# A change to a kernel

A Trainium2 kernel in raw Bass. Each change is traced through the code before it is run; then its result is given, and at the end why.

## The inputs

From the reference program:

~~~python
kernel_name = 'mk_xattn_ffn_d1_seqx_r4_f78b94'
~~~

The reference program's inputs, by name, type and shape:

~~~text
x: float32 [4, 512, 256]
ctx_1024: float32 [4, 1024, 256]
mask_BxS2_ik0: int32 [4, 1024]
L0_xattn_w_q: float32 [256, 256]
L0_xattn_w_k: float32 [256, 256]
L0_xattn_w_v: float32 [256, 256]
L0_xattn_w_o: float32 [256, 256]
L0_ffn_ln1_weight: float32 [256]
L0_ffn_ln1_bias: float32 [256]
L0_ffn_ln2_weight: float32 [256]
L0_ffn_ln2_bias: float32 [256]
L0_ffn_qkv_weight: float32 [384, 256]
L0_ffn_proj_weight: float32 [256, 256]
L0_ffn_router_weight: float32 [8, 256]
L0_ffn_moe_w1: float32 [8, 256, 512]
L0_ffn_moe_w2: float32 [8, 512, 256]
~~~

## The kernel

This version passes the check below. Parts that the changes do not touch are left out, as marked.

~~~python
import numpy as np
import collections
import concourse.bass as bass
from concourse import mybir
from contextlib import ExitStack
F32 = mybir.dt.float32
F32R = mybir.dt.float32r
BF16 = mybir.dt.bfloat16
I32 = mybir.dt.int32
U32 = mybir.dt.uint32
ALU = mybir.AluOpType
ACT = mybir.ActivationFunctionType
AX = mybir.AxisListType
P = 128
B, SQ, SK, D = 4, 512, 1024, 256
H, DK = 16, 16
KC = D // P
QT, KT = SQ // P, SK // P
# ... lines 19 to 22 left out
UNITS = 2 * B
QUADS = 2 * UNITS
GROUPS = QUADS * KT
# ... lines 26 to 29 left out
LEAD = 3
GROUP_COST = 2.3
JOB_COST = {"q": 1.4, "k": 1.4, "v": 1.4, "oP": 1.4, "xT": 1.0, "oT": 1.0, "out": 0.5}
def attention_order():
    def maxes(quad):
        return [("max", quad, hp, qt, kh) for hp in range(2) for qt in range(QT) for kh in range(2)] + [("nm", quad), ("mxt", quad)]
    before = [("rate", 0), ("xn", 0), ("w", "q"), ("c", 0, 1), ("w", "k"), ("mask", 0), ("xT", 0), ("k", 0, 1, 0), ("k", 0, 1, 1), ("rope", 0, 1), ("c", 0, 0),
              ("q", 0, 0), ("q", 0, 1), ("rope", 0, 2), ("k", 0, 0, 0), ("k", 0, 0, 1), ("rope", 0, 0), ("w", "v"), ("w", "o")]
    before += [("v", 0, g, n) for g in range(2) for n in range(2)]
    before += [("rate", 1), ("c", 1, 0), ("k", 1, 0, 0), ("k", 1, 0, 1), ("rope", 1, 0), ("c", 1, 1)] + maxes(0)[:16]
    before += [("k", 1, 1, 0), *maxes(0)[16:], ("k", 1, 1, 1), ("rope", 1, 1)]
    timed = []
    for t in range(1, B):
        g = 32 * (t - 1)
        timed += [(g + 5.8, ("xn", t)), (g + 7, ("xT", t)), (g + 8.5, ("q", t, 0)), (g + 10, ("q", t, 1)), (g + 10, ("rope", t, 2))]
        timed += [(g + x, ("v", t, n // 2, n % 2)) for n, x in enumerate((11.5, 13.5, 15, 16.5))]
    for t in range(2, B):
        g = 32 * (t - 2)
        timed += [(g + 14.5, ("c", t, 0)), (g + 17.5, ("c", t, 1))]
        timed += [(g + x, ("k", t, n // 2, n % 2)) for n, x in enumerate((18.5, 21, 23.5, 26))] + [(g + 21, ("rope", t, 0)), (g + 26, ("rope", t, 1))]
    for quad in range(QUADS - 1):
        timed.append((8 * quad + 9.3, ("out", quad)))
    for b in range(B - 1):
        g = 32 * b + 32
        timed += [(g + 2.2, ("oT", b)), (g + 3.5, ("oP", b, 0)), (g + 5.5, ("oP", b, 1))]
    lengths = [GROUP_COST + sum(JOB_COST.get(j[0], 0) for t, j in timed if int(t) == g) for g in range(GROUPS)]
    begins = [sum(lengths[:g]) for g in range(GROUPS + 1)]
    def when(g):
        return begins[int(g)] + (g - int(g)) * lengths[int(g)]
    def place(time):
        g = next(g for g in range(GROUPS) if begins[g + 1] > time)
        return g + (time - begins[g]) / lengths[g]
    for quad in range(1, QUADS):
        first, last = when(max(8 * (quad - 1) - LEAD, 0)), when(8 * quad - LEAD)
        todo = maxes(quad)
        timed += [(place(first + (last - first) * n / (len(todo) - 1)), j) for n, j in enumerate(todo[:-1])] + [(place(last) + 0.6, todo[-1])]
    timed.sort(key=lambda x: x[0])
    def steps_of(g):
        here = [j for t, j in timed if int(t) == g]
        tops, rest = [[j for j in here if (j[0] in ("max", "nm")) == is_max] for is_max in (True, False)]
# ... lines 70 to 91 stand in the diff
    order, index, before, group_steps, after = attention_order()
    def sb(name, shape, dt=F32):
        return ctx.enter_context(nc.sbuf_tensor(name, shape, dt))
    def sem(name):
        return ctx.enter_context(nc.semaphore(name))
    w_hi = {w: sb(f"w{w}_hi", [P, KC, D], F32R) for w in "qkvo"}
    w_lo = {w: sb(f"w{w}_lo", [P, KC, D], F32R) for w in "qkvo"}
    tab = sb("tab", [P, 2, 2, 512])
# ... lines 100 to 119 left out
    mxp, tiny = sb("mxp", [8, SQ]), sb("tiny", [P, 1])
# ... lines 121 to 129 left out
    attn = sb("attn", [P, QT, D])
# ... lines 131 to 145 left out
    turned_out = [sem(f"turned_out{i}") for i in range(3)]
    values_prepared, filled = sem("values_prepared"), sem("filled")
    var_set, std_set = sem("var_set"), sem("std_set")
    dve_step, pool_step = sem("dve_step"), sem("pool_step")
    pe_done, dve_done, act_done, pool_done = sem("pe_done"), sem("dve_done"), sem("act_done"), sem("pool_done")
    score_ready, exp_done, pv_done, outT_set = sem("score_ready"), sem("exp_done"), sem("pv_done"), sem("outT_set")
    BY_DVE = {("rope", 0, 2), ("rope", 0, 0)}
# ... lines 153 to 159 stand in the diff
        return j[0] == "c" and j[1] > 0 or j in (("w", "v"), ("w", "o"))
    def on_dve(j):
        return j[0] in ("xn", "xT", "max", "nm", "out", "oT", "oP", "moments") or j in (("c", 0, 0), ("c", 0, 1)) or j in BY_DVE or (j[0] in ("q", "k") and turned_by_dve(j)) or (j[0] == "w" and not lo_by_pool(j))
    def on_pool(j):
        return lo_by_pool(j) or (j[0] == "rope" and j not in BY_DVE)
    def counted(mine):
        n, out = 0, {}
        for j in order:
# ... lines 168 to 172 left out
    def in_ring(j):
        return j[0] in ("q", "k", "v", "mxt", "score")
    ring = [j for j in before if in_ring(j)]
    for now in group_steps:
        ring += [("score", j) if what == "score" else j for what, j in now if what == "score" or what in ("begin", "job") and in_ring(j)]
    ring_no = {j: n for n, j in enumerate(ring)}
    wide_no = counted(lambda j: on_pe(j) and not in_ring(j))
    wide_jobs = list(wide_no)
    def by_pe(j):
        return pe_done, pe_no[j]
    def by_act(j):
        return act_done, act_no[j]
    def by_dve(j):
        return dve_done, dve_no[j]
    def by_pool(j):
        return pool_done, pool_no[j]
    def by_splitter(j):
        return by_pool(j) if lo_by_pool(j) else by_dve(j)
    def by_turner(j):
        return by_dve(j) if j in BY_DVE else by_pool(j)
    def slot_of(j):
        return narrow[ring_no[j] % 3][:, :] if in_ring(j) else wide[wide_no[j] % 2]
    def emptied(j):
        if j[0] == "score":
            return exp_done, j[1] + 1
        return by_act(j) if in_ring(j) and not (j[0] in ("q", "k") and turned_by_dve(j)) else by_dve(j)
# ... lines 199 to 205 stand in the diff
    in_sets = [j for j in blocks if j != ("rope", 0, 2)]
    def set_of(b, part):
        return 2 if (b, part) == (0, 2) else in_sets.index(("rope", b, part)) % 2
    def sets_stored(j):
        i = set_of(*j[1:])
        return turned_out[i], 48 * (1 if i == 2 else in_sets.index(j) // 2 + 1)
    def set_before(j):
        return in_sets[in_sets.index(j) - 2] if j in in_sets[2:] else None
    c_blocks = [(j[1], j[2]) for j in order if j[0] == "c" and j[1:] != (0, 0)]
    k_blocks = [j for j in blocks if j[2] < 2]
    def kept(j):
        n = k_blocks.index(j)
# ... lines 218 to 220 left out
    def _(sp):
# ... lines 222 to 224 left out
        def load_context(b, g):
            n = c_blocks.index((b, g))
# ... lines 227 to 229 left out
        def load_keep(b, g):
            n = k_blocks.index(("rope", b, g))
# ... lines 232 to 270 left out
        def load_max_rows(quad):
            u, h = quad // 2, 2 * (quad % 2)
            sp.wait_ge(*by_act(("mxt", quad)))
# ... lines 274 to 359 left out
    def _(pool):
        steps = [0]
# ... lines 362 to 364 left out
        def settle():
            pool.wait_ge(pool_step, steps[0])
# ... lines 367 to 376 left out
        for j in order:
            if not on_pool(j):
                continue
            if j[0] == "c":
                b, g = j[1:]
                pool.wait_ge(c_in, 16 * (c_blocks.index((b, g)) + 1))
# ... lines 383 to 386 left out
            elif j[0] == "w":
                pool.wait_ge(*by_act(j))
                lower(nc.gpsimd, w_lo[j[1]], wraw[j[1]], w_hi[j[1]]).then_inc(pool_done, 1)
            else:
                b, part = j[1:]
                pool.wait_ge(*by_act(("q", b, 1) if part == 2 else ("k", b, part, 1)))
# ... lines 393 to 425 left out
    def _(act):
# ... lines 427 to 430 left out
        act.dma_start(ident[:, :], io["ident"]).then_inc(ident_in, 16)
# ... lines 432 to 437 left out
        def job(j):
# ... lines 439 to 445 left out
            if kind == "w":
                act.wait_ge(w_in[j[1]], 16)
                nc.scalar.activation(w_hi[j[1]][:, :, :], wraw[j[1]], ACT.Copy).then_inc(act_done, 1)
                return
            act.wait_ge(*by_pe(j))
            slot = slot_of(j)
# ... lines 452 to 475 left out
            nc.scalar.activation(dst, src, ACT.Copy).then_inc(act_done, 1)
        def exponential(n):
# ... lines 478 to 480 left out
            nc.scalar.activation(probs[:, n % NP, :], narrow[ring_no["score", n] % 3][:, :], ACT.Exp, scale=DK ** -0.5).then_inc(exp_done, 1)
        def take_out(quad):
# ... lines 483 to 485 left out
            nc.scalar.activation(outT[:, :], values[:, :], ACT.Copy).then_inc(outT_set, 1)
# ... lines 487 to 509 left out
    def _(dve):
        steps = [0]
# ... lines 512 to 514 left out
        def settle():
            dve.wait_ge(dve_step, steps[0])
# ... lines 517 to 533 left out
        nc.vector.memset(values[:, :], 0.0).then_inc(values_prepared, 1)
        for j in order:
# ... lines 536 to 544 left out
            if on_pe(j):
                dve.wait_ge(*by_pe(j))
                slot = slot_of(j)
            if kind == "xn":
                b = j[1]
                if b == 1:
                    dve.wait_ge(*by_pe(("xT", 0)))
                elif b > 1:
                    dve.wait_ge(*by_pe(("oT", b - 2)))
# ... lines 554 to 556 left out
            elif kind == "moments":
                dve.wait_ge(*by_dve(("oP", B - 2, 1)))
# ... lines 559 to 564 left out
            elif kind == "w":
                dve.wait_ge(*by_act(j))
# ... lines 567 to 577 left out
            elif kind in ("xT", "oT"):
                dve.wait_ge(*by_act(j))
                last = nc.vector.tensor_tensor(xT_lo[:, :, :], slot[:, :, :], xT_hi[:, :, :].bitcast(F32), ALU.subtract)
            elif kind == "rope":
                b, part = j[1:]
                dve.wait_ge(*by_dve(("q", b, 1) if part == 2 else ("k", b, part, 1)))
# ... lines 584 to 602 left out
            elif kind == "nm":
                quad = j[1]
                dve.wait_ge(*by_dve(("max", quad, 1, QT - 1, 1)))
                step(nc.vector.tensor_reduce(nm[:, :, :, :], mx[quad % 2][:, :, :, :, :], axis=AX.X, op=ALU.max, negate=True))
                settle()
                if quad >= 2:
                    dve.wait_ge(*by_pe(("mxt", quad - 2)))
# ... lines 610 to 612 left out
            elif kind == "out":
                b, first = j[1] // 4, 64 * (j[1] % 4)
                if b > 0 and first == 0:
                    dve.wait_ge(*by_pe(("oT", b - 1)))
                if first == 0 and b + 1 < B:
                    dve.wait_ge(*by_pe(("xT", b + 1)))
                if j[1] > 0:
                    dve.wait_ge(*by_dve(("out", j[1] - 1)))
# ... lines 621 to 632 left out
    def _(pe):
# ... lines 634 to 646 left out
        def project_inputs(j):
            kind = j[0]
            if kind == "q" and j[2] == 0:
                pe.wait_ge(*by_dve(("xT", j[1])))
# ... lines 651 to 656 left out
            elif kind == "oP":
                pe.wait_ge(*by_dve(("oT", j[1])))
                pe.wait_ge(*by_splitter(("w", "o")))
        def project(j, halves):
            kind, slot = j[0], slot_of(j)
# ... lines 662 to 687 left out
        def job(j):
# ... lines 689 to 691 left out
            slot = slot_of(j)
            if slot_emptied(j):
                pe.wait_ge(*slot_emptied(j))
            if kind == "xT":
                pe.wait_ge(*by_dve(("xn", j[1])))
                for k in range(KC):
                    for t in range(QT):
                        last = nc.tensor.transpose(slot[:, k, P * t:P * t + P], xn[:, t, P * k:P * k + P], ident[:, :])
            elif kind in ("q", "k", "v", "oP"):
                project_inputs(j)
                last = project(j, (0, 1))
            elif kind == "max":
# ... lines 704 to 708 left out
                    pe.wait_ge(stack_in[u % 3], 64 * (u // 3 + 1))
                for i in (1, 0):
                    r = HALF * i
                    last = nc.tensor.matmul(slot[:, i, :], qst[u % 3][r:r + R_MAX, h, P * qt:P * qt + P],
                                            kst[u % 3][r:r + R_MAX, h, 512 * kh:512 * kh + 512], start=True, stop=True)
            elif kind == "mxt":
                pe.wait_ge(*by_dve(("nm", j[1])))
# ... lines 716 to 721 stand in the diff
                    last = nc.tensor.transpose(slot[:, 0, P * qt:P * qt + P], outT[:, P * qt:P * qt + P], ident[:, :])
            elif kind == "oT":
                pe.wait_ge(*by_dve(("out", 4 * j[1] + 3)))
                for k in range(KC):
                    for t in range(QT):
                        last = nc.tensor.transpose(slot[:, k, P * t:P * t + P], attn[:, t, P * k:P * k + P], ident[:, :])
            last.then_inc(pe_done, 1)
        def score(n):
# ... lines 730 to 734 left out
            if slot_emptied(("score", n)):
                pe.wait_ge(*slot_emptied(("score", n)))
            nc.tensor.matmul(narrow[ring_no["score", n] % 3][:, :], kst[u % 3][r:r + R_ALL, h, P * kt:P * kt + P],
                             qst[u % 3][r:r + R_ALL, h, :], start=True, stop=True).then_inc(score_ready, 1)
        def weigh(g):
# ... lines 740 to 743 left out
            if g % 32 == 0:
                pe.wait_ge(*by_act(("v", b, 1, 1)))
            if kt == 0 and g > 0:
                pe.wait_ge(outT_set, g // 8)
            for hq in range(4):
                h = 4 * (g // 8 % 4) + hq
                last = nc.tensor.matmul(values[32 * hq:32 * hq + DK + 1, :], vaug[b % 2][:, kt, h, :], probs[:, (4 * g + hq) % NP, :],
                                        start=kt == 0, stop=kt == KT - 1)
            last.then_inc(pv_done, 1)
        for j in before:
            job(j)
        for now in group_steps:
            for what, j in now:
                if what == "score":
                    score(j)
# ... lines 759 to 764 left out
                else:
                    job(j)
        weigh(GROUPS - 1)
        for j in after:
            job(j)
E_, F, EH = 8, 512, 4
FC = F // P
REP = H // EH
QKV = D + 2 * EH * DK
LEAST = -3.4028234663852886e38
TOKENS = B * SQ
TILES = 2 * TOKENS // P + E_ - 1
ROWS = (E_ - 1) * TOKENS + TILES * P
WIDE = D + 2
FAR = 1 << 24
def second_block_order():
    work = {"moments": ("DVE", 2.2), "root": ("ACT", 0.3), "again": ("DVE", 0.8), "rates": ("DVE", 0.8), "first": ("ACT", 2.1), "T": ("PE", 0.7), "Thi": ("ACT", 1.3), "Tlo": ("DVE", 0.7),
            "qkv": ("PE", 1.3), "qkvout": ("ACT", 0.5), "score": ("DVE", 2.0), "top": ("DVE", 0.9), "exps": ("ACT", 0.6), "shares": ("DVE", 1.4), "v0": ("ACT", 0.4), "mix": ("DVE", 1.2),
            "ao": ("PE", 1.6), "Ahi": ("ACT", 0.6), "Alo": ("DVE", 0.7), "keep": ("ACT", 2.1), "proj": ("PE", 1.0), "hadd": ("DVE", 0.7), "res": ("POOL", 1.0),
            "stats": ("DVE", 2.1), "rn": ("DVE", 0.4), "n2": ("ACT", 2.1), "twin": ("DVE", 0.8), "T2": ("PE", 0.7), "full2": ("ACT", 0.7), "router": ("PE", 1.3), "lsub": ("DVE", 0.5),
            "rexp": ("ACT", 0.4), "gates": ("DVE", 2.0), "rank": ("PE", 0.8), "place": ("DVE", 1.5), "scatter": ("POOL", 8.5)}
    needs = {("moments", 0): [], ("root", 0, 0): [("moments", 0)], ("again", 0): [("root", 0, 0)], ("root", 0, 1): [("again", 0)], ("rates", 0): [("root", 0, 1)]}
    def add(item, *after):
        needs[item] = [i for i in after if i[1] >= 0]
    for j in range(QT):
# ... lines 790 to 801 stand in the diff
            add(("qkvout", j, s), ("qkv", j, s), ("mix", j - 2, B - 1), ("v0", j - 2))
            if s > 0:
                add(("score", j, s), ("qkvout", j, s), ("qkvout", j, s - 1), ("ao", j - 1, s))
                add(("mix", j, s), ("shares", j), ("mix", j, s - 1) if s > 1 else ("mix", -1, s))
            add(("ao", j, s), ("mix", j, s) if s > 0 else ("v0", j), ("Alo", j - 1, KC - 1))
            add(("proj", j, s), ("Alo", j, KC - 1), ("hadd", j, 0) if s > 1 else ("hadd", j - 1, 1))
        for half in range(2):
            add(("hadd", j, half), ("proj", j, 2 * half + 1), ("keep", j))
        add(("v0", j), ("qkvout", j, 0), ("ao", j - 1, 0))
        add(("top", j), *(("score", j, s) for s in range(1, B)))
        add(("exps", j), ("top", j))
        add(("shares", j), ("exps", j))
        add(("res", j), ("hadd", j, 1), ("hadd", j, 0))
        add(("stats", j), ("hadd", j, 1), ("hadd", j, 0), ("rn", j - 1))
        add(("root", j, 2), ("stats", j))
        add(("rn", j), ("root", j, 2), ("n2", j - 1))
        add(("n2", j), ("rn", j), ("scatter", j - 2))
        add(("twin", j), ("n2", j))
        add(("router", j), ("full2", j, 0), ("full2", j, KC - 1), ("lsub", j - 1), ("place", j - 1))
        add(("lsub", j), ("router", j), ("place", j - 1))
# ... lines 822 to 824 left out
        add(("place", j), ("rank", j), ("twin", j))
        add(("scatter", j), ("place", j), ("scatter", j - 1))
    free, ended, order = collections.Counter(), {}, []
    while len(ended) < len(needs):
# ... lines 829 to 831 left out
        item = min(ready, key=lambda i: (begin(i), i[1]))
        engine, cost = work[item[0]]
        free[engine] = ended[item] = begin(item) + cost
        order.append((begin_of(ended, item, cost), item))
    return [item for _, item in sorted(order, key=lambda x: x[0])]
def begin_of(ended, item, cost):
    return ended[item] - cost
def second_block(nc, ctx, io, xt, wide, narrow, values, w1, w2, split_dram, ident, lncol, mv1, list_dram, out, table, keep, far, y_first, y_in):
    order = second_block_order()
    index = {item: n for n, item in enumerate(order)}
    (w1_hi, w1_lo), (w2_hi, w2_lo) = w1, w2
    def sb(name, shape, dt=F32):
        return ctx.enter_context(nc.sbuf_tensor(name, shape, dt))
    def sem(name):
        return ctx.enter_context(nc.semaphore(name))
    router, tiny = sb("router", [P, KC, E_]), sb("tiny2", [P, 3 * QT + 2])
# ... lines 848 to 863 left out
    full, full2 = sb("full", [P, KC, 512]), sb("full2", [P, KC, 512])
    yT_hi, yT_lo = w1_hi[:, E_ - 2, :, :], w1_lo[:, E_ - 2, :, :]
# ... lines 866 to 876 left out
    chosen, both = sb("chosen", [P, 2, B, E_]), sb("both", [P, B, E_], BF16)
# ... lines 878 to 883 left out
    before, farther, shorter = (prod[:, i:i + 2, :].rearrange("p s d -> p (s d)")[:, 0:TILES * (E_ - 1)].rearrange("p (n e) -> p n e", e=E_ - 1) for i in (0, 2, 4))
    stride, fewer = sb("stride", [P, E_ - 1]), sb("fewer", [P, E_ - 1])
    found, past = prod[:, 6, 0:3 * TILES].rearrange("p (r n) -> p r n", r=3), prod[:, 7, 0:TILES]
    T_bank, T2_bank = narrow[0:2]
    qkv_banks = [wide[0][:, i, 0:QKV] for i in range(2)]
    ao_banks = [wide[1][:, i, :] for i in range(2)]
    proj_bank = narrow[2]
    router_bank, rank_bank, total_bank = values[:, 0:B * E_], values[:, B * E_:2 * B * E_], values[:, 2 * B * E_:2 * B * E_ + E_]
    xv = xt[:, :, :].rearrange("p (s t) d -> p s t d", s=B)
    pe_done, act_done, dve_done = sem("pe_done2"), sem("act_done2"), sem("dve_done2")
    dve_step = sem("dve_step2")
# ... lines 895 to 897 left out
    scattered = [sem(f"scattered{j}") for j in range(QT)]
    table_set = sem("table_set")
    ON_PE = ("T", "qkv", "ao", "proj", "T2", "router", "rank")
    ON_ACT = ("root", "first", "Thi", "qkvout", "exps", "v0", "Ahi", "keep", "n2", "full2", "rexp")
    ON_DVE = ("moments", "again", "rates", "Tlo", "score", "top", "shares", "mix", "Alo", "hadd", "stats", "rn", "lsub", "gates", "place", "twin")
    def counted(kinds):
        n, out = 0, {}
        for item in order:
# ... lines 906 to 909 left out
    pe_no, act_no, dve_no = counted(ON_PE), counted(ON_ACT), counted(ON_DVE)
    def by_pe(*item):
        return pe_done, pe_no[item]
    def by_act(*item):
        return act_done, act_no[item]
    def by_dve(*item):
        return dve_done, dve_no[item]
    def shared(j, s, a):
# ... lines 918 to 923 stand in the diff
        return a.rearrange("p (g r d) -> p g r d", g=EH, r=REP)
    block = ctx.enter_context(nc.Block())
    @block.sync
    def _(sp):
        def load_expert(e):
            for i, (hi, lo) in enumerate((w1, w2)):
                for n, dst in enumerate((hi, lo)):
# ... lines 931 to 951 left out
        for j in range(QT):
            sp.wait_ge(scattered[j], 16 * 8)
        for n in range(EARLY):
            sp.dma_start(y_first[:, n, :].bitcast(U32), list_dram[bass.ds(starts[n], P), :]).then_inc(y_in[n], 16)
# ... lines 956 to 958 left out
    def _(pool):
        sum_rows = out.rearrange("(s t p) d -> t p s d", s=B, p=P)
        for item in order:
            if item[0] == "res":
                j = item[1]
                pool.wait_ge(*by_dve("hadd", j, 0))
                pool.wait_ge(*by_dve("hadd", j, 1))
                pool.wait_ge(x_out, 16 * QT)
                pool.dma_start(sum_rows[j], hs[j % 2][:, :, :], accum_op=ALU.add).then_inc(sum_out[j], 16)
            elif item[0] == "scatter":
                j = item[1]
                pool.wait_ge(*by_dve("place", j))
                for i in range(2):
                    for s in range(B):
                        pool.indirect_dma_start(list_dram, bass.IndirectOffsetOnAxis(rows_to[:, j, i, s:s + 1], 0),
                                                lists[j % 2][:, i, s, :].bitcast(U32), None).then_inc(scattered[j], 16)
    @block.scalar
    def _(act):
        tabled = [item for item in order if item[0] in ("root", "exps", "rexp")]
        def load_table_for_next(item):
            if tabled.index(item) + 1 < len(tabled):
                comes = tabled[tabled.index(item) + 1][0]
                if (comes == "root") != (item[0] == "root"):
                    nc.scalar.activation(tiny[:, tabled.index(item):tabled.index(item) + 1], ident[:, 0:1], ACT.Sqrt if comes == "root" else ACT.Exp)
        for item in order:
            kind = item[0]
            if kind == "root":
                j, r = item[1:]
                act.wait_ge(*by_dve(("moments", "again", "stats")[r], j))
                if r < 2:
                    nc.scalar.activation(std1[:, :, :], var1[:, :, :], ACT.Sqrt).then_inc(act_done, 1)
                else:
                    nc.scalar.activation(std[:, :], varc[:, :], ACT.Sqrt).then_inc(act_done, 1)
                if r > 0:
                    load_table_for_next(item)
            elif kind == "first":
                j = item[1]
                act.wait_ge(*by_dve("rates", 0))
                if j > 0:
                    act.wait_ge(*by_pe("T", j - 1, KC - 1))
                for s in range(B):
                    last = nc.scalar.activation(norm[:, s, :], xv[:, s, j, :], ACT.Identity, scale=rate2[:, j, s:s + 1], bias=shift2[:, j, s:s + 1])
                last.then_inc(act_done, 1)
            elif kind == "Thi":
                j, k = item[1:]
                act.wait_ge(*by_pe("T", j, k))
                if j == 0 and k == 0:
                    act.wait_ge(first_in, 16)
                if j > 0:
# ... lines 1008 to 1015 stand in the diff
                if j > 1:
                    act.wait_ge(*by_dve("mix", j - 2, B - 1))
                nc.scalar.activation(qkvs[j % 2][:, s, :], qkv_banks[s % 2], ACT.Copy).then_inc(act_done, 1)
            elif kind == "exps":
                act.wait_ge(*by_dve("top", item[1]))
                nc.scalar.activation(share[:, :, :, :], share[:, :, :, :], ACT.Exp, scale=DK ** -0.5).then_inc(act_done, 1)
                load_table_for_next(item)
            elif kind == "v0":
                j = item[1]
                act.wait_ge(*by_act("qkvout", j, 0))
                if j > 0:
                    act.wait_ge(*by_pe("ao", j - 1, 0))
                nc.scalar.activation(prod[:, 0, :].rearrange("p (g r d) -> p g r d", g=EH, r=REP), value(j, 0), ACT.Copy).then_inc(act_done, 1)
            elif kind == "Ahi":
# ... lines 1030 to 1033 left out
                nc.scalar.activation(aT_hi[:, c, :], ao_banks[c], ACT.Copy).then_inc(act_done, 1)
            elif kind == "keep":
                j = item[1]
                if j > 1:
                    act.wait_ge(*by_act("n2", j - 2))
                    act.wait_ge(sum_out[j - 2], 16)
                for s in range(B):
                    last = nc.scalar.activation(hs[j % 2][:, s, :], xv[:, s, j, :], ACT.Identity, scale=rate1[:, j, s:s + 1], bias=shift1[:, j, s:s + 1])
                last.then_inc(act_done, 1)
            elif kind == "n2":
                j = item[1]
                act.wait_ge(*by_dve("rn", j))
                if j > 1:
                    act.wait_ge(*by_pe("T2", j - 2, KC - 1))
                    act.wait_ge(scattered[j - 2], 16 * 8)
                for s in range(B):
                    last = nc.scalar.activation(lists[j % 2][:, 0, s, 0:D], hs[j % 2][:, s, :], ACT.Identity, scale=rstd[:, s:s + 1], bias=shift[:, s:s + 1])
                last.then_inc(act_done, 1)
            elif kind == "full2":
                j, k = item[1:]
                act.wait_ge(*by_pe("T2", j, k))
                if j > 0:
                    act.wait_ge(*by_pe("router", j - 1))
                nc.scalar.activation(full2[:, k, :], turned_bank(j, k)[:, :], ACT.Identity, scale=lncol[:, 2, k:k + 1], bias=lncol[:, 3, k:k + 1]).then_inc(act_done, 1)
            elif kind == "rexp":
                act.wait_ge(*by_dve("lsub", item[1]))
                nc.scalar.activation(logits[:, :, :], logits[:, :, :], ACT.Exp).then_inc(act_done, 1)
                load_table_for_next(item)
    @block.vector
    def _(dve):
        steps = [0]
# ... lines 1065 to 1067 left out
        def settle():
            dve.wait_ge(dve_step, steps[0])
# ... lines 1070 to 1078 left out
        for item in order:
# ... lines 1080 to 1093 left out
            elif kind == "again":
                dve.wait_ge(*by_act("root", item[1], 0))
# ... lines 1096 to 1102 left out
            elif kind == "rates":
                dve.wait_ge(*by_act("root", item[1], 1))
# ... lines 1105 to 1110 left out
            elif kind == "Tlo":
                j, k = item[1:]
                dve.wait_ge(*by_act("Thi", j, k))
                last = nc.vector.tensor_tensor(yT_lo[:, k, :], full[:, k, :], yT_hi[:, k, :].bitcast(F32), ALU.subtract)
            elif kind == "score":
                j, s = item[1:]
                part = prod[:, SLOT[s]:SLOT[s] + s + 1, :]
                dve.wait_ge(*by_act("qkvout", j, s))
# ... lines 1119 to 1129 left out
            elif kind == "shares":
                dve.wait_ge(*by_act("exps", item[1]))
# ... lines 1132 to 1141 left out
            elif kind == "Alo":
                j, c = item[1:]
                dve.wait_ge(*by_act("Ahi", j, c))
                last = nc.vector.tensor_tensor(aT_lo[:, c, :], ao_banks[c], aT_hi[:, c, :].bitcast(F32), ALU.subtract)
            elif kind == "hadd":
                j, i = item[1:]
                dve.wait_ge(*by_pe("proj", j, 2 * i + 1))
                dve.wait_ge(*by_act("keep", j))
# ... lines 1150 to 1160 left out
            elif kind == "rn":
                j = item[1]
                dve.wait_ge(*by_act("root", j, 2))
                if j > 0:
                    dve.wait_ge(*by_act("n2", j - 1))
# ... lines 1166 to 1168 left out
            elif kind == "twin":
                j = item[1]
                dve.wait_ge(*by_act("n2", j))
                if j == 0:
                    dve.wait_ge(const_in, 16 * 9)
                if j > 1:
                    dve.wait_ge(scattered[j - 2], 16 * 8)
# ... lines 1176 to 1184 left out
            elif kind == "gates":
                j = item[1]
                dve.wait_ge(*by_act("rexp", j))
# ... lines 1188 to 1235 left out
        step(nc.vector.tensor_tensor(before[:, :, :], steps39[:, :].unsqueeze(2).to_broadcast([P, TILES, E_ - 1]),
                                     ends[:, 0:E_ - 1].unsqueeze(1).to_broadcast([P, TILES, E_ - 1]), ALU.is_ge))
        step(nc.vector.scalar_tensor_tensor(out=fewer[:, :], in0=tiles_f[:, 0:E_ - 1], scalar=-1.0 * P, in1=fewer[:, :], op0=ALU.mult, op1=ALU.add))
        settle()
        step(nc.vector.tensor_tensor(farther[:, :, :], before[:, :, :], stride[:, :].unsqueeze(1).to_broadcast([P, TILES, E_ - 1]), ALU.mult))
        step(nc.vector.tensor_tensor(shorter[:, :, :], before[:, :, :], fewer[:, :].unsqueeze(1).to_broadcast([P, TILES, E_ - 1]), ALU.mult))
        step(nc.vector.tensor_reduce(found[:, 0, :], before[:, :, :], axis=AX.X, op=ALU.add))
        settle()
        step(nc.vector.tensor_tensor(found[:, 2, 1:], found[:, 0, 1:], found[:, 0, 0:TILES - 1], ALU.not_equal))
# ... lines 1245 to 1259 left out
        dve.wait_ge(table_set, 2)
    @block.tensor
    def _(pe):
        def product(dst, hi, lo, cols, w_hi, w_lo):
            for i, (a, w) in enumerate(((hi, w_hi), (hi, w_lo), (lo, w_hi))):
                for k in range(KC):
                    last = nc.tensor.matmul(dst, a[:, k, cols], w[:, k, :], start=(i, k) == (0, 0), stop=(i, k) == (2, KC - 1))
# ... lines 1267 to 1272 stand in the diff
                continue
# ... lines 1274 to 1309 stand in the diff
                pe.wait_ge(router_in, 16)
                if j > 0:
                    pe.wait_ge(*by_dve("place", j - 1))
                for s in range(B):
                    for k in range(KC):
                        last = nc.tensor.matmul(router_bank[:, E_ * s:E_ * s + E_], full2[:, k, token_tile(s)], router[:, k, :], start=k == 0, stop=k == KC - 1)
            else:
                pe.wait_ge(*by_dve("gates", j))
                chosen_by = both[:, :, :].rearrange("p s e -> p (s e)")
                ones = every[:, :]
                nc.tensor.matmul(rank_bank, below[:, :], chosen_by, start=True, stop=False)
                for d in range(1, B):
                    nc.tensor.matmul(rank_bank[:, E_ * d:], ones, chosen_by[:, 0:E_ * (B - d)], start=False, stop=d == B - 1)
# ... lines 1323 to 1330 stand in the diff
def experts_block(nc, ctx, wide, narrow, values, w1, w2, ident, lncol, list_dram, out, table, keep, far, y_first, y_in):
    (w1_hi, w1_lo), (w2_hi, w2_lo) = w1, w2
    def sb(name, shape, dt=F32):
        return ctx.enter_context(nc.sbuf_tensor(name, shape, dt))
# ... lines 1335 to 1341 stand in the diff
    hT_hi, hT_lo = ([sb(f"h_{n}{i}", [P, FC, P], F32R) for i in range(2)] for n in ("hi", "lo"))
    res = [sb(f"res{i}", [P, D]) for i in range(PIECES)]
    y_banks = [wide[0][:, i, 0:D].rearrange("p (k t) -> p k t", k=KC) for i in range(2)]
    up_banks = [wide[1][:, i, :] for i in range(2)]
    h_banks = [narrow[i][:, :].rearrange("p (f t) -> p f t", f=FC) for i in range(2)]
    down_banks = [narrow[2][:, 0:D], values[:, 0:D]]
    y_turned, up_done, h_turned, down_done = sem("y_turned"), sem("up_done"), sem("h_turned"), sem("down_done")
    y_hi_set, y_lo_set, gelu_set, h_hi_set, h_lo_set, res_set = (sem(n) for n in ("y_hi_set", "y_lo_set", "gelu_set", "h_hi_set", "h_lo_set", "res_set"))
# ... lines 1350 to 1357 left out
    def _(sp):
        for n in range(EARLY, TILES):
# ... lines 1360 to 1362 left out
            sp.dma_start(rows(n).bitcast(U32), list_dram[bass.ds(start, P), :]).then_inc(y_in[n % SLOTS], 16)
        for n in range(TILES - LANES, TILES):
            sp.wait_ge(*add_of(n))
    @block.gpsimd
    def _(pool):
        for n in range(TILES):
            if n > LANES:
                turn_of = pool.value_load(table[0:1, 2, n:n + 1], min_val=16, max_val=16 * TILES)
# ... lines 1371 to 1377 left out
            pool.indirect_dma_start(out, bass.IndirectOffsetOnAxis(token[:, n:n + 1], 0), res[n % PIECES][:, :], None,
                                    bounds_check=TOKENS - 1, oob_is_err=False, compute_op=ALU.add).then_inc(landed[n % LANES], 16)
    @block.scalar
    def _(act):
        def split_y(n):
# ... lines 1383 to 1385 left out
            for k in range(KC):
                affine = {"scale": lncol[:, 2, k:k + 1], "bias": lncol[:, 3, k:k + 1]}
                nc.scalar.activation(yT[n % 2][:, k, :], y_banks[n % 2][:, k, :], ACT.Identity, **affine)
                last = nc.scalar.activation(yT_hi[n % 2][:, k, :], y_banks[n % 2][:, k, :], ACT.Identity, **affine)
            last.then_inc(y_hi_set, 1)
        def gelu(n):
            act.wait_ge(up_done, n + 1)
            if n >= 2:
                act.wait_ge(h_turned, n - 1)
            nc.scalar.activation(act_out[n % 2][:, :], up_banks[n % 2], ACT.Gelu_apprx_tanh).then_inc(gelu_set, 1)
        def split_h(n):
            act.wait_ge(h_turned, n + 1)
# ... lines 1398 to 1403 stand in the diff
                split_h(n - 1)
            if n + 1 < TILES:
                split_y(n + 1)
            gelu(n)
        split_h(TILES - 1)
    @block.vector
    def _(dve):
        def mask(n):
# ... lines 1412 to 1414 left out
            nc.vector.tensor_tensor(token[:, n:n + 1], rows(n)[:, D:D + 1].bitcast(U32), far[:, n:n + 1], ALU.bitwise_or).then_inc(token_set, 1)
        def split_y(n):
            dve.wait_ge(y_hi_set, n + 1)
            nc.vector.tensor_tensor(yT_lo[n % 2][:, :, :], yT[n % 2][:, :, :], yT_hi[n % 2][:, :, :].bitcast(F32), ALU.subtract).then_inc(y_lo_set, 1)
# ... lines 1419 to 1421 left out
        def weigh(n):
# ... lines 1423 to 1426 left out
            nc.vector.tensor_scalar(res[n % PIECES][:, :], down_banks[n % 2], rows(n)[:, D + 1:D + 2], None, ALU.mult).then_inc(res_set, 1)
# ... lines 1428 to 1430 left out
        for n in range(TILES):
            if n > 0:
                split_h(n - 1)
            if n + 1 < TILES:
                split_y(n + 1)
            if n + 2 < TILES:
# ... lines 1437 to 1440 left out
        weigh(TILES - 1)
    @block.tensor
    def _(pe):
        def turn_y(n):
            pe.wait_ge(kept, n + 1)
            if n >= 2:
                pe.wait_ge(y_lo_set, n - 1)
            for k in range(KC):
                last = nc.tensor.transpose(y_banks[n % 2][:, k, :], rows(n)[:, P * k:P * k + P], ident[:, :])
            last.then_inc(y_turned, 1)
        def load(n):
            return pe.value_load(table[0:1, 0, n:n + 1], min_val=0, max_val=E_ - 1)
        def up(n, e):
# ... lines 1454 to 1456 left out
            for i, (a, w) in enumerate(((yT_hi, w1_hi), (yT_hi, w1_lo), (yT_lo, w1_hi))):
# ... lines 1458 to 1461 left out
        def turn_h(n):
# ... lines 1463 to 1465 left out
            for f in range(FC):
                last = nc.tensor.transpose(h_banks[n % 2][:, f, :], act_out[n % 2][:, P * f:P * f + P], ident[:, :])
            last.then_inc(h_turned, 1)
        def down(n, e):
            pe.wait_ge(h_lo_set, n + 1)
            if n >= 2:
                pe.wait_ge(res_set, n - 1)
            for i, (a, w) in enumerate(((hT_hi, w2_hi), (hT_hi, w2_lo), (hT_lo, w2_hi))):
                for f in range(FC):
# ... lines 1475 to 1484 stand in the diff
                turn_y(n + 1)
            up(n, experts[n])
            if n > 0:
                down(n - 1, experts.pop(n - 1))
            turn_h(n)
        down(TILES - 1, experts.pop(TILES - 1))
def tables():
    inv = 1.0 / np.float32(10000.0) ** (np.arange(0, DK, 2, dtype=np.float32) / DK)
    ang = np.arange(SK, dtype=np.float32)[:, None] * inv.astype(np.float32)[None, :]
    c, s = (np.repeat(v.T, P // (DK // 2), axis=0) for v in (np.cos(ang), np.sin(ang)))
# ... lines 1495 to 1497 left out
    token = np.arange(P)[:, None, None] + P * np.arange(QT)[None, :, None] + SQ * np.arange(B)[None, None, :]
    tokid = np.broadcast_to(token[:, :, None, :], (P, QT, 2, B)).astype(np.uint32)
    one = np.uint16(0x3F80)
    return {"tab": np.ascontiguousarray(turn), "ident": np.eye(P, dtype=np.float32), "iota": np.tile(experts, (P, 1)),
            "region": np.tile(TOKENS * experts, (P, 1)), "below": np.where(rows[:, None] < rows[None, :], one, np.uint16(0)),
            "every": np.full((P, P), one), "tokid": np.ascontiguousarray(tokid), "steps39": np.tile(np.arange(TILES, dtype=np.float32), (P, 1)), "lane": rows[:, None], "turns": np.tile(16.0 * ((np.arange(TILES, dtype=np.float32) - 1) // LANES), (P, 1)).astype(np.float32),
            "upto": np.tile((experts[None, :, None] >= experts[None, None, :]).astype(np.float32), (P, 1, 1))}
def program(nc, io, out):
    with ExitStack() as ctx:
        xt = ctx.enter_context(nc.sbuf_tensor("xt", [P, NT, D], F32))
        wide = [ctx.enter_context(nc.psum_tensor(f"wide{i}", [P, 2, 512], F32)) for i in range(2)]
        narrow = [ctx.enter_context(nc.psum_tensor(f"narrow{i}", [P, 512], F32)) for i in range(3)]
        values = ctx.enter_context(nc.psum_tensor("values", [P, 512], F32))
        ident = ctx.enter_context(nc.sbuf_tensor("ident", [P, P], F32))
        mv1 = ctx.enter_context(nc.sbuf_tensor("mv1", [P, QT, B, 2], F32))
        split_dram = {n: [nc.dram_tensor(f"{n}_{half}", [P, size], F32, kind="Internal").ap() for half in ("hi", "lo")] for n, size in (("wqkv", KC * QKV), ("wproj", KC * D))}
        for n in ("w1", "w2"):
            split_dram[n] = [[nc.dram_tensor(f"{n}_{half}{e}", [P, KC * F], F32, kind="Internal").ap() for half in ("hi", "lo")] for e in range(E_)]
        list_dram = nc.dram_tensor("list_rows", [ROWS, WIDE], U32, kind="Internal").ap()
        with ExitStack() as part:
            cross_attention(nc, part, io, xt, wide, narrow, values, ident, mv1, split_dram, list_dram)
# ... lines 1519 to 1525 left out
        lncol = ctx.enter_context(nc.sbuf_tensor("lncol", [P, 4, KC], F32))
# ... lines 1527 to 1530 left out
def kernel(**inputs):
# ... lines 1532 to 1534 left out
    T = np.ascontiguousarray
# ... lines 1536 to 1556 left out
~~~

## The check

Each version is built for the chip and then run in the instruction-level simulator with its race detector on. The run must end, and the outputs must be finite and agree with the reference within bounds. A version can fail by a data race, a semaphore race, a deadlock, NaN or inf, wrong values, a read of memory that it has not written, or a refusal by the build. The simulator fills memory that was never written with NaN and refuses most reads of bytes that still belong to an earlier tile.

## Change 1, to the kernel above

~~~diff
--- before.py
+++ after.py
@@ -70,22 +70,23 @@
         first, later = rest[:1], rest[1:]
         early = tops[:1] if len(tops) > 2 else []
         tops = tops[len(early):]
-        steps = [("score", 4 * g)] + [("job", j) for j in early + first] + [("score", 4 * g + 1), ("score", 4 * g + 2)] + [("job", j) for j in tops[:1]]
+        steps = [("score", 4 * g)] + [("job", j) for j in early + first] + [("score", 4 * g + 1)] + [("job", j) for j in tops[:1] or [("warm", g)] * (g > GROUPS - 11)] + [("score", 4 * g + 2)]
         steps += [("weigh", g - 1)] * (g > 0) + [("score", 4 * g + 3)]
         for n in range(max(len(tops) - 1, len(later))):
             steps += [("job", j) for j in tops[1 + n:2 + n] + later[n:n + 1]]
         return steps
     steps = [steps_of(g) for g in range(GROUPS)]
-    after = [("moments", 0), ("out", QUADS - 1), ("oT", B - 1), ("oP", B - 1, 0), ("oP", B - 1, 1)]
+    after = [("moments", 0), ("warm", GROUPS), ("out", QUADS - 1), ("warm", GROUPS + 1), ("oT", B - 1), ("warm", GROUPS + 2), ("oP", B - 1, 0), ("oP", B - 1, 1)]
     order = before + [j for now in steps for what, j in now if what in ("job", "finish")] + after
     index = {j: n for n, j in enumerate(order)}
-    assert len(index) == len(timed) + len(before) + len(after)
+    assert len(index) == len(order)
     for b in range(1, B):
         assert index[("xT", b)] < index[("out", 4 * (b - 1))]
         assert b < 2 or index[("oT", b - 2)] < index[("xn", b)] and index[("oP", b - 2, 1)] < index[("xT", b)]
         assert index[("q", b, 1)] < index.get(("oT", b - 1), len(order))
         assert all(index[("v", b - 1, g, 1)] < index[("c", b, g)] for g in range(2))
     return order, index, before, steps, after
+WARM = {GROUPS: 3, GROUPS + 1: 3, GROUPS + 2: 8}
 FILL = 684
 FILL_AT = range(5, 62)
 def cross_attention(nc, ctx, io, xt, wide, narrow, values, ident, mv1, split_dram, list_dram):
@@ -153,7 +154,7 @@
     def turned_by_dve(j):
         return ("rope", j[1], 2 if j[0] == "q" else j[2]) in BY_DVE
     def on_pe(j):
-        return j[0] in ("xT", "q", "k", "v", "max", "mxt", "out", "oT", "oP")
+        return j[0] in ("xT", "q", "k", "v", "max", "mxt", "out", "oT", "oP", "warm")
     def on_act(j):
         return j[0] in ("w", "xT", "v", "mxt", "oT") or (j[0] in ("q", "k") and not turned_by_dve(j))
     def lo_by_pool(j):
@@ -199,7 +200,7 @@
     def slot_emptied(j):
         if in_ring(j):
             return emptied(ring[ring_no[j] - 3]) if ring_no[j] >= 3 else None
-        return emptied(wide_jobs[wide_no[j] - 3]) if wide_no[j] >= 3 else None
+        return emptied(wide_jobs[wide_no[j] - 3]) if wide_no[j] >= 3 and wide_jobs[wide_no[j] - 3][0] != "warm" else None
     def last_before(j, kinds):
         return next((i for i in reversed(order[:index[j]]) if i[0] in kinds), None)
     blocks = [j for j in order if j[0] == "rope"]
@@ -716,6 +717,9 @@
                 for qt in range(QT):
                     last = nc.tensor.transpose(slot[0:8, P * qt:P * qt + P],
                                                mh[j[1] % 2][:, qt, :, :, :].rearrange("p i l h -> p (i l h)").bitcast(F32), ident[:, :])
+            elif kind == "warm":
+                for i in range(WARM.get(j[1], 1)):
+                    last = nc.tensor.matmul(slot[:, 0, 0:P], ident[:, :], ident[:, :], start=True, stop=True)
             elif kind == "out":
                 pe.wait_ge(outT_set, j[1] + 1)
                 for qt in range(QT):
@@ -790,12 +794,12 @@
         add(("first", j), ("rates", 0), ("T", j - 1, KC - 1))
         add(("keep", j), ("rates", 0), ("res", j - 2), ("n2", j - 2), ("qkvout", j, B - 1))
         for k in range(KC):
-            add(("T", j, k), ("first", j), ("Thi", j, 0) if k else ("Thi", j - 1, KC - 1))
+            add(("T", j, k), ("first", j), ("Thi", j - 1, k) if j < 2 else ("Thi", j, 0) if k else ("Thi", j - 1, KC - 1))
             add(("Thi", j, k), ("T", j, k), ("qkv", j - 1, B - 1), ("Tlo", j - 1, k))
             add(("Tlo", j, k), ("Thi", j, k))
             add(("Ahi", j, k), ("ao", j, B - 1), ("proj", j - 1, B - 1))
             add(("Alo", j, k), ("Ahi", j, k))
-            add(("T2", j, k), ("n2", j), (("Thi", j, 1) if j == QT - 1 else ("full2", j, 0)) if k else ("full2", j - 1, KC - 1))
+            add(("T2", j, k), ("n2", j), (("Thi", j, 1) if j == QT - 1 else ("full2", j, 0)) if k else ("full2", j - 1, KC - 1) if j > 0 else ("Thi", 1, 1))
             add(("full2", j, k), ("T2", j, k), ("router", j - 1))
         for s in range(B):
             add(("qkv", j, s), ("Tlo", j, KC - 1), ("qkvout", j - (s < 2), (s + 2) % B))
@@ -918,6 +922,8 @@
         return qkvs[j % 2][:, s, a:a + EH * DK].rearrange("p (g r d) -> p g r d", g=EH, r=1).to_broadcast([P, EH, REP, DK])
     def value(j, s):
         return shared(j, s, D + EH * DK)
+    def first_bank(j, k):
+        return T2_bank if j < 2 and k == 1 else T_bank
     def turned_bank(j, k):
         return T_bank if (j, k) == (QT - 1, 1) else T2_bank
     def by_group(a):
@@ -1008,8 +1014,8 @@
                     act.wait_ge(*by_pe("qkv", j - 1, B - 1))
                     act.wait_ge(*by_dve("Tlo", j - 1, k))
                 affine = {"scale": lncol[:, 0, k:k + 1], "bias": lncol[:, 1, k:k + 1]}
-                nc.scalar.activation(full[:, k, :], T_bank[:, :], ACT.Identity, **affine)
-                nc.scalar.activation(yT_hi[:, k, :], T_bank[:, :], ACT.Identity, **affine).then_inc(act_done, 1)
+                nc.scalar.activation(full[:, k, :], first_bank(j, k)[:, :], ACT.Identity, **affine)
+                nc.scalar.activation(yT_hi[:, k, :], first_bank(j, k)[:, :], ACT.Identity, **affine).then_inc(act_done, 1)
             elif kind == "qkvout":
                 j, s = item[1:]
                 act.wait_ge(*by_pe("qkv", j, s))
@@ -1267,6 +1273,9 @@
             return last
         def token_tile(s):
             return slice(P * s, P * s + P)
+        def keep_clock(bank, products):
+            for i in range(products):
+                nc.tensor.matmul(bank[:, 0:P], ident[:, :], ident[:, :], start=True, stop=True)
         for item in order:
             kind = item[0]
             if kind not in ON_PE:
@@ -1274,36 +1283,45 @@
             j = item[1]
             if kind in ("T", "T2"):
                 k = item[2]
-                pe.wait_ge(*by_act("first" if kind == "T" else "n2", j))
-                bank = T_bank if kind == "T" else turned_bank(j, k)
+                bank = first_bank(j, k) if kind == "T" else turned_bank(j, k)
                 if kind == "T2" and (j, k) == (QT - 1, 1):
                     pe.wait_ge(*by_act("Thi", j, 1))
-                elif (j, k) > (0, 0):
+                elif kind == "T2" and (j, k) == (0, 0):
+                    pe.wait_ge(*by_act("Thi", 1, 1))
+                elif kind == "T" and j < 2:
+                    if j > 0:
+                        pe.wait_ge(*by_act("Thi", j - 1, k))
+                else:
                     pe.wait_ge(*by_act("Thi" if kind == "T" else "full2", j - (k == 0), KC - 1 if k == 0 else 0))
+                keep_clock(bank, WARM.get(item, 0))
+                pe.wait_ge(*by_act("first" if kind == "T" else "n2", j))
                 for s in range(B):
                     src = norm[:, s, :] if kind == "T" else lists[j % 2][:, 0, s, 0:D]
                     last = nc.tensor.transpose(bank[:, token_tile(s)], src[:, P * k:P * k + P], ident[:, :])
             elif kind == "qkv":
                 s = item[2]
+                if (j, s) >= (0, 2):
+                    pe.wait_ge(*by_act("qkvout", j - (s < 2), (s + 2) % B))
+                keep_clock(qkv_banks[s % 2], WARM.get(item, 0))
                 pe.wait_ge(*by_dve("Tlo", j, KC - 1))
                 pe.wait_ge(small_in[0], 32)
-                if (j, s) >= (0, 2):
-                    pe.wait_ge(*by_act("qkvout", j - (s < 2), (s + 2) % B))
                 last = product(qkv_banks[s % 2], yT_hi, yT_lo, token_tile(s), qkvw_hi, qkvw_lo)
             elif kind == "ao":
                 s = item[2]
-                pe.wait_ge(*(by_dve("mix", j, s) if s > 0 else by_act("v0", j)))
                 if j > 0:
                     pe.wait_ge(*by_dve("Alo", j - 1, KC - 1))
+                keep_clock(ao_banks[0][:, token_tile(s)], WARM.get(item, 0))
+                pe.wait_ge(*(by_dve("mix", j, s) if s > 0 else by_act("v0", j)))
                 for c in range(KC):
                     for t in range(s + 1):
                         last = nc.tensor.matmul(ao_banks[c][:, token_tile(s)], prod[:, SLOT[s] + t, P * c:P * c + P], ident[:, :], start=t == 0, stop=t == s)
             elif kind == "proj":
                 s = item[2]
+                if (j, s) >= (0, 2):
+                    pe.wait_ge(*by_dve("hadd", j - (s < 2), 1 - s // 2))
+                keep_clock(proj_bank, WARM.get(item, 0))
                 pe.wait_ge(*by_dve("Alo", j, KC - 1))
                 pe.wait_ge(small_in[1], 32)
-                if (j, s) >= (0, 2):
-                    pe.wait_ge(*by_dve("hadd", j - (s < 2), 1 - s // 2))
                 last = product(proj_bank[:, D * (s % 2):D * (s % 2) + D], aT_hi, aT_lo, token_tile(s), projw_hi, projw_lo)
             elif kind == "router":
                 pe.wait_ge(*by_act("full2", j, KC - 1))
@@ -1323,8 +1341,13 @@
                 for s in range(B):
                     last = nc.tensor.matmul(total_bank, ones, both[:, s, :], start=s == 0, stop=s == B - 1)
             last.then_inc(pe_done, 1)
+        pe.wait_ge(*by_dve("place", QT - 1))
+        keep_clock(T_bank, WARM_END)
+        pe.wait_ge(scattered[QT - 1], 16 * 8)
+        keep_clock(T_bank, WARM_LANDED)
 EARLY = 2
-WARM = 12
+WARM_END, WARM_LANDED, WARM_FIRST = 45, 12, 8
+WARM = {("T", 0, 0): 22, ("qkv", 0, 0): 10, ("qkv", 1, 0): 8}
 SLOTS = 8
 LANES = 4
 PIECES = 6
@@ -1335,7 +1358,7 @@
     def sem(name):
         return ctx.enter_context(nc.semaphore(name))
     y_rest = sb("y", [P, TILES - EARLY, WIDE])
-    token = sb("token", [P, TILES], U32)
+    token, tiny = sb("token", [P, TILES], U32), sb("tiny3", [P, 1])
     yT = [sb(f"y_full{i}", [P, KC, P]) for i in range(2)]
     yT_hi, yT_lo = ([sb(f"y_{n}{i}", [P, KC, P], F32R) for i in range(2)] for n in ("hi", "lo"))
     act_out = [sb(f"gelu{i}", [P, F]) for i in range(2)]
@@ -1398,6 +1421,7 @@
             if n >= 2:
                 act.wait_ge(down_done, n - 1)
             nc.scalar.activation(hT_hi[n % 2][:, :, :], h_banks[n % 2], ACT.Copy).then_inc(h_hi_set, 1)
+        nc.scalar.activation(tiny[:, :], ident[:, 0:1], ACT.Gelu_apprx_tanh)
         split_y(0)
         for n in range(TILES):
             if n > 0:
@@ -1475,10 +1499,10 @@
                     last = nc.tensor.matmul(down_banks[n % 2], a[n % 2][:, f, :], w[:, bass.ds(e, 1), f, :].rearrange("p e n -> p (e n)"),
                                             start=(i, f) == (0, 0), stop=(i, f) == (2, FC - 1))
             last.then_inc(down_done, 1)
+        turn_y(0)
+        for i in range(WARM_FIRST):
+            nc.tensor.matmul(values[:, P:2 * P], ident[:, :], ident[:, :], start=True, stop=True)
         experts = {0: load(0)}
-        for i in range(WARM):
-            nc.tensor.matmul(down_banks[1][:, :] if i % 2 else down_banks[0][:, :], w1_hi[:, 0, 0, 0:P], w1_hi[:, 0, 0, 0:D], start=True, stop=True)
-        turn_y(0)
         for n in range(TILES):
             if n + 1 < TILES:
                 experts[n + 1] = load(n + 1)
~~~

### Trace

1. The diff, hunk by hunk.
- `steps_of`: score 4g+2 moves behind the first `tops` job; `("warm", g)` is added where there is none and g > 117.
- `after` gets three warms; the assert changes; a first `WARM` dict appears.
- `on_pe` and `slot_emptied` learn "warm"; the PE `job` gets a warm branch writing `slot[:, 0, 0:P]` of a wide pair.
- Second block: new needs for T and T2; `first_bank` uses `narrow[1]` for T(0,1) and T(1,1); Thi reads it; waits move around `keep_clock`; products are added at the end into `T_bank`.
- Constants: `WARM` is rebound; `WARM_END`, `WARM_LANDED`, `WARM_FIRST` appear.
- Experts: `tiny3`, an early Gelu, `turn_y(0)` moved before `load(0)`, and the warm-up now writes `values[:, P:2P]`.

2. Warm keys. B=4, so QUADS=16 and GROUPS=128. The last nm is placed at 117.6, so groups 118 to 127 have no `tops` and each gets one warm. With 128, 129 and 130 the keys are unique, and `len(index) == len(order)` holds for them. The conditional parses as `tops[:1] or ([...] * bool)`, as meant.

3. Does the moved score create a cycle? The job put ahead of it is a max or nm. A max waits for its stack load and for a wide slot freed by DVE. DVE walks `order`, and jobs preceding this max also precede it in the shared step list. `ring` is rebuilt from the same list, so ring slots and exp counts follow. The omitted ACT loop cannot be checked, but nothing printed makes a max wait on score 4g+2 or its exponential.

4. Is a wide slot overwritten too early once a warm returns None? `wide_jobs[wide_no[j] - 3]` with counts from 1 is the job two before, the same parity. Around group 121: call out14 number n, warm121 n+1, warm122 n+2. Warm122 shares out14's slot and waits `emptied(out14)`, its DVE count. Warm121 follows warm120 in its slot. Later warms need nothing, since PE itself already passed the wait. Warm118 and warm119 each look back to a max, or to warm118's neighbour in the other slot, and wait for DVE.

5. The tail: warm128 (a), out15 (b), warm129 (a), oT3 (b), warm130 (a), oP0 (b), oP1 (a). out15 follows warm127 in b. oT3 waits DVE out15. oP0 waits DVE oT3, which itself waits on ACT's read. oP1 follows warm130 in a. ACT and DVE read b while warm130 writes a, which are different banks.

6. Does the warm product disturb an open accumulation? The Trainium skill's PSUM page says a starting matmul clears has_written over its whole 2 KiB bank. The group open across kt sits in `values`; warm writes wide, whose projections finish inside one job. The operands are fp32 `ident` with 128x128 shapes and 512 B of output per partition, the operand used by the fp32 transposes. Each warm ends in `last.then_inc(pe_done, 1)` and is counted through `on_pe`.

7. `WARM` is assigned twice at module level. When the kernel is built, the second dict is in force. `WARM.get(128, 1)` finds only tuple keys and gives 1, so there is one product instead of 3 or 8. That alters timing only; there is no name error.

8. Second block, T waits by hand. T(0,0) uses narrow0 and T(0,1) uses narrow1, with no earlier reader in this block. T(1,0) waits Thi(0,0); T(1,1) waits Thi(0,1). T(2,0) goes to the else branch and waits Thi(1,1), while narrow0's last reader is Thi(1,0). T2(0,0) writes narrow1 after Thi(1,1). T2(0,1) waits full2(0,0); T2(1,0) waits full2(0,1). The final T2(3,1) in narrow0 still waits Thi(3,1).

9. Could Thi(1,1) come before Thi(1,0), or Tlo(j,1) before Tlo(j,0)? T(0,0) and T(0,1) tie on begin and j; `min` keeps the first candidate, and k is added in order. The ready list is among the omitted lines; candidates in insertion order give k=0 first. With T costing 0.7, Thi(0,0) starts first and Thi(0,1) beats first(1) through its smaller j. Then T(1,0), T(1,1) follow. Both Thi(1,k) wait for qkv(0,3) and each for its own T(1,k), a tie of these two T again settled to k=0. So the waits on Tlo(j,1) and Thi(1,1) cover both halves.

10. Deadlock from T2(0,0) waiting on Thi(1,1)? The need is also in `needs`: the conditional gives `("Thi", 1, 1)` only for k=0, j=0. Thi(1,1) needs first(1), qkv(0,3) and Tlo(0,1), none of which needs T2. The order is sorted by start and costs are positive, so each queue follows it.

11. `keep_clock` places. T(0,0): 22 products into narrow0 before the first-wait; the previous block's ACT readers of narrow belong to a block already left with its stack. qkv(0,0): bank wide0/0, unused so far here. qkv(1,0): `by_act("qkvout", 0, 2)` precedes the products, and qkvout(0,2) is that bank's last reader. ao and proj get zero products; their waits only change places, and all remain before the real products.

12. End: T_bank's last reader is full2(3,1), and router(3) made PE wait `by_act("full2", 3, 1)`. DVE reads `values`, a different bank. `scattered[3]` receives 2 x 4 DMAs x 16 = 128, equal to the wait. Scatter depends on place, not on these products, so it ends.

13. Experts. `tiny3` has one writer and no reader; its input `ident` was loaded long before. It adds 4 bytes. `turn_y(0)` waits `kept` >= 1, raised outside PE, and formerly stood just before the loop too. The warm-up writes `values`; no `down` has run, and down(1) rewrites it with a starting matmul. The removed warm-up carried no wait. `load(0)` only moves later.

14. Weighing. No certain fault appears. The riskiest new access is T(1,1) and then T2(0,0) sharing narrow1; it closes with `pe.wait_ge(*by_act("Thi", j - 1, k))` and `pe.wait_ge(*by_act("Thi", 1, 1))`. The remaining doubt lies in the omitted ready list and the block boundary before the 22 early products. The forecast is a pass.

Verdict before the run: it passes the check (chance of passing: 87 in 100).

### Result

The version passed the check. It also gave the right result on a Trainium2 chip.

## Why change 1 passed

A near version failed with a data race:

~~~text
PsumBankConflict: PSUM bank conflict (core 0): DVE READ(values) and the earlier PE WRITE(values) both use PSUM bank 7, partitions 0-31, and nothing orders them: the earlier instruction is PE instruction #2642 and engine DVE is only synchronized with PE instructions through #2633.
Prior Instruction I-8320 :  PE Matmult out=[dt.float32@values_set+128:[[512, 128], [1, 128]]] in=[dt.float32@ident_set:[[128, 128], [1, 128]], dt.float32@ident_set:[[128, 128], [1, 128]]] start_tensor_calc=True stop_tensor_calc=True tile_size=(128, 128) tile_position=(0, 0) 
[cut]
~~~

From that version to this one (the hunks that bear on the fault; 4 others are left out):

~~~diff
--- before.py
+++ after.py
@@ -1274,8 +1274,7 @@
         def token_tile(s):
             return slice(P * s, P * s + P)
-        def keep_clock(products):
+        def keep_clock(bank, products):
             for i in range(products):
-                nc.tensor.matmul(values[:, P:2 * P], ident[:, :], ident[:, :], start=True, stop=True)
-        keep_clock(WARM_START)
+                nc.tensor.matmul(bank[:, 0:P], ident[:, :], ident[:, :], start=True, stop=True)
         for item in order:
             kind = item[0]
@@ -1339,11 +1342,11 @@
                     last = nc.tensor.matmul(total_bank, ones, both[:, s, :], start=s == 0, stop=s == B - 1)
             last.then_inc(pe_done, 1)
-            keep_clock(WARM_AFTER.get(item, 0))
-        keep_clock(WARM_END)
+        pe.wait_ge(*by_dve("place", QT - 1))
+        keep_clock(T_bank, WARM_END)
         pe.wait_ge(scattered[QT - 1], 16 * 8)
-        keep_clock(WARM_LANDED)
+        keep_clock(T_bank, WARM_LANDED)
 EARLY = 2
-WARM_START, WARM_END, WARM_LANDED, WARM_FIRST = 22, 50, 12, 8
-WARM_AFTER = {("T", 0, 0): 5, ("T", 0, 1): 8, ("T", 1, 0): 4, ("T", 1, 1): 10}
+WARM_END, WARM_LANDED, WARM_FIRST = 45, 12, 8
+WARM = {("T", 0, 0): 22, ("qkv", 0, 0): 10, ("qkv", 1, 0): 8}
 SLOTS = 8
 LANES = 4
~~~

The rule is in the message and the Trainium skill's PSUM page: engines must be ordered per bank and 32-partition quadrant, not per column. The risk lies in idle products that follow an increment of `pe_done`: that increment does not cover them, so an engine that waited only for it may read their bank while they write.

The near version wrote them to `values[:, P:2 * P]`. Its message has DVE reading `values` in bank 7 while PE instruction #2642 writes there and DVE is synchronized only through #2633, nine instructions earlier. `rank_bank` and `router_bank` lie in that bank at other columns. The call is not named. Likely it is `keep_clock(WARM_END)`, unwaited after the last rank and beside `place`.

This version passes a bank to `keep_clock` and puts the waits first. The last products go to `T_bank` after `pe.wait_ge(*by_dve("place", QT - 1))`. Its last reader, full2(3,1), is already covered by the router's `pe.wait_ge(*by_act("full2", j, KC - 1))`. Earlier, `("T", 0, 0)` uses narrow0 before any reader in that block. `("qkv", 1, 0)` follows the wait on qkvout(0,2), the last reader of its bank. The products in `values` in the experts block come before any `down` there. The chip run was also right.

The trace in hindsight. Step 12 decided it, with step 11: the bank's last reader was found and its wait named. Step 14 ranked narrow1 as riskiest, though the near run broke in `values`.

Step 2, "The last nm is placed at 117.6", is false: `todo[-1]` is the mxt, at 117.6, and nm lies 16/17 of the way from 109 to 117 in time, so before 117. Ten warms, 118 to 127, still follow. Step 3, "is a max or nm", is false for groups 118 to 127, where it is `("warm", g)`.

Step 9 rests on the left-out ready list, step 3 partly on the left-out ACT loop, and steps 11 and 13 on the block boundary. The pass settles these doubts for this version.

To carry over. When filler matmuls are added on PE, name the last reader of the whole PSUM bank they write and check that PE waits for it first; an increment issued before them does not cover them, and disjoint columns do not help.
